# A change to a kernel

A Trainium2 kernel in Tile. Each change is traced through the code before it is run; then its result is given, and at the end why.

## The inputs

The reference program's inputs, by name, type and shape:

~~~text
x: float32 [6250, 256]
src: int32 [100000]
dst: int32 [100000]
edge_type_8: int32 [100000]
L0_gnn_W1: float32 [256, 128]
L0_gnn_b1: float32 [128]
L0_gnn_W2: float32 [128, 256]
L0_gnn_b2: float32 [256]
L0_ffn_router_w: float32 [8, 256]
L0_ffn_w1: float32 [8, 256, 256]
L0_ffn_b1: float32 [8, 256]
L0_ffn_w2: float32 [8, 256, 256]
L0_ffn_b2: float32 [8, 256]
L1_gnn_W: float32 [8, 256, 256]
L1_gnn_attn_src: float32 [8, 32]
L1_gnn_attn_dst: float32 [8, 32]
L1_ffn_Wr: float32 [256, 8]
L1_ffn_br: float32 [8]
L1_ffn_W1: float32 [8, 256, 512]
L1_ffn_b1: float32 [8, 512]
L1_ffn_W2: float32 [8, 512, 256]
L1_ffn_b2: float32 [8, 256]
L1_ffn_gamma: float32 [256]
L1_ffn_beta: float32 [256]
~~~

## The kernel

This version passes the check below. Parts that the changes do not touch are left out, as marked.

~~~python
from contextlib import ExitStack
import concourse.bass as bass
import concourse.tile as tile
from concourse import mybir
from concourse.masks import make_identity
from concourse._compat import with_exitstack
F32 = mybir.dt.float32
FR = mybir.dt.float32r
BF16 = mybir.dt.bfloat16
I32 = mybir.dt.int32
AF = mybir.ActivationFunctionType
ALU = mybir.AluOpType
AX = mybir.AxisListType
ET = mybir.EngineType
PSUM = bass.MemoryType.PSUM
DRAM = bass.MemoryType.DRAM
P = 128
N = 6250
NT = 49
NP = NT * P
D = 256
HID = 128
E = 100000
NB = 784
JB, PB = 7, 112
RECROWS = (NB + 1) * P
R = 8
H = 8
HD = 32
NX = 8
FF = 512
HW = D + H
BIG = 2.0 ** 100
CAP = 977.0
W = 80
GB = 4
NG = NB // GB
NW = NP + W
BB = 16
NBAT = NB // BB
PS = 119
NS = JB * PS
SK = NS // NT
CG = 2
FG = 4
# ... lines 46 to 52 stand in the diff
                        m_wr, m_br, m_w1, m_b1, m_w2, m_b2, m_gamma, m_beta, out):
    nc = tc.nc
    def bcast_row(ap, width):
        return bass.AP(tensor=ap.tensor, offset=ap.offset, ap=[[0, P], [1, width]])
    def gather(dst, table, idx):
        nc.gpsimd.indirect_dma_start(out=dst, out_offset=None, in_=table,
                                     in_offset=bass.IndirectOffsetOnAxis(ap=idx, axis=0))
    def registers(row, engines, high):
        _, vals = nc.values_load_multi_w_load_instructions(
            row, engines=engines, min_val=0, max_val=high,
            skip_runtime_bounds_check_because="clamped where they are computed")
        return vals
    dram = ctx.enter_context(tc.tile_pool(name="dram", bufs=1, space=DRAM))
    rec2 = dram.tile([RECROWS, 4], I32, name="rec2")
    blocks_tab = dram.tile([NB, P * 4], I32, name="blocks_tab")
    xb_tab = dram.tile([NP, D], F32, name="xb_tab")
    g1_tab = dram.tile([NP, HID], F32, name="g1_tab")
    g2_tab = dram.tile([NP, 3 * HID], BF16, name="g2_tab")
    x2_tab = dram.tile([NP, D], F32, name="x2_tab")
    h_tab = dram.tile([NP * R, HW], F32, name="h_tab")
    sdst_tab = dram.tile([NW, 3, R * H], BF16, name="sdst_tab")
    typ_tab = dram.tile([P, NB], F32, name="typ_tab")
    si_tab = dram.tile([P, NB], I32, name="si_tab")
    dloc_tab = dram.tile([P, NB], F32, name="dloc_tab")
    neg_tab = dram.tile([PB, JB * (2 * P + 2)], BF16, name="neg_tab")
    sd_tab = dram.tile([P, NB * H], F32, name="sd_tab")
    const = ctx.enter_context(tc.tile_pool(name="const", bufs=1))
    small = ctx.enter_context(tc.tile_pool(name="small", bufs=2))
    ident = const.tile([P, P], F32, name="ident")
    make_identity(nc, ident)
    identb = const.tile([P, P], BF16, name="identb")
    nc.vector.tensor_copy(identb, ident)
    prow_i = const.tile([P, 1], I32, name="prow_i")
    nc.gpsimd.iota(prow_i, pattern=[[0, 1]], base=0, channel_multiplier=1)
    pcol = const.tile([P, 1], F32, name="pcol")
    nc.vector.tensor_copy(pcol, prow_i)
    colf = const.tile([P, P], F32, name="colf")
    nc.gpsimd.iota(colf.bitcast(I32), pattern=[[1, P]], base=0, channel_multiplier=0)
    nc.vector.tensor_copy(colf, colf.bitcast(I32))
    ones = const.tile([P, P], F32, name="ones")
    nc.vector.memset(ones, 1.0)
    exp_i = const.tile([P, NX], F32, name="exp_i")
    nc.vector.tensor_scalar(exp_i, colf[:, :NX], -float(NX), None, op0=ALU.add)
    col8 = const.tile([P, P, 8], BF16, name="col8")
    nc.vector.tensor_copy(col8, colf[:, :, None].to_broadcast([P, P, 8]))
    base_f = const.tile([P, NG], F32, name="base_f")
    dinv = const.tile([P, NT], F32, name="dinv")
    rounds_i = const.tile([1, 1], I32, name="rounds_i")
    roff0 = const.tile([P, 1], F32, name="roff0")
    one_round = const.tile([P, 1], F32, name="one_round")
    base_i = const.tile([1, NG], I32, name="base_i")
    basef = const.tile([1, NG], F32, name="basef")
    roff = const.tile([P, 1], F32, name="roff")
    def rsqrt_steps(dst, src, eps, n):
        v = small.tile([P, n], F32, name="rs_v", tag=f"rs_v{n}")
        nc.vector.tensor_scalar(v, src, eps, None, op0=ALU.add)
        yield
        s = small.tile([P, n], F32, name="rs_s", tag=f"rs_s{n}")
        y = small.tile([P, n], F32, name="rs_y", tag=f"rs_y{n}")
        nc.vector.tensor_scalar(y.bitcast(I32), v.bitcast(I32), 1, None, op0=ALU.logical_shift_right)
        yield
        nc.vector.tensor_scalar(y.bitcast(I32), y.bitcast(I32), -1.0, float(0x5F3759DF), op0=ALU.mult, op1=ALU.add)
        yield
        for i in range(3):
            nc.vector.tensor_mul(s, y, y)
            yield
            nc.vector.scalar_tensor_tensor(s, s, -0.5, v, op0=ALU.mult, op1=ALU.mult)
            yield
            nc.vector.scalar_tensor_tensor(dst if i == 2 else y, s, 1.5, y, op0=ALU.add, op1=ALU.mult)
            yield
    def rsqrt(dst, src, eps, n):
        for _ in rsqrt_steps(dst, src, eps, n):
            pass
    def layernorm(dsts, tiles):
        n = len(tiles)
        mv = small.tile([P, n, 2], F32, name="ln_mv", tag=f"ln_mv{n}")
        for i, t in enumerate(tiles):
            st = small.tile([P, 6], F32, name="ln_st", bufs=4)
            nc.vector.bn_stats(st, t)
            nc.vector.bn_aggr(mv[:, i, :], st)
# ... lines 133 to 203 left out
                same = ep2.tile([P, P], F32, name="same")
# ... lines 205 to 215 left out
                at = ep2.tile([P, 1], F32, name="at")
# ... lines 217 to 322 left out
        ph = psAB.tile([P, FG, HID], F32, name="ph", tag="ph", bufs=2)
# ... lines 324 to 358 left out
    def conv_groups(groups, wp, pp):
        for g0 in range(groups.start, groups.stop, 16):
            gg = range(g0, min(g0 + 16, groups.stop))
# ... lines 362 to 510 left out
    with tc.tile_pool(name="stage", bufs=2, side="right") as sg:
# ... lines 512 to 522 left out
        mid = sg.tile([3 * NX, 2], F32, name="mid", bufs=1)
        nc.vector.tensor_scalar(mid[:, 0:1], pcol[:3 * NX], float(NX), None, op0=ALU.is_ge)
        nc.vector.tensor_scalar(mid[:, 1:2], pcol[:3 * NX], float(2 * NX), None, op0=ALU.is_lt)
        nc.vector.tensor_mul(mid[:, 0:1], mid[:, 0:1], mid[:, 1:2])
        b2l = sg.tile([3 * NX, D], F32, name="b2l", bufs=1)
        nc.vector.tensor_sub(b2l, b2s, b2h.bitcast(F32))
        nc.vector.tensor_scalar(b2l, b2l, mid[:, 0:1], None, op0=ALU.mult)
        nc.vector.tensor_scalar(mid[:, 1:2], mid[:, 0:1], -1.0, 1.0, op0=ALU.mult, op1=ALU.add)
        nc.vector.scalar_tensor_tensor(e_b2, b2h.bitcast(F32), mid[:, 1:2], b2l, op0=ALU.mult, op1=ALU.add)
# ... lines 532 to 582 left out
    psAB.release()
    def softmax8(wp, dst, src, n):
        m = wp.tile([P, n], F32, name="sm_m", tag=f"sm_m{n}")
        nc.vector.tensor_reduce(m, src, axis=AX.X, op=ALU.max)
        nc.vector.tensor_tensor(dst, src, m[:, :, None].to_broadcast([P, n, NX]), ALU.subtract)
        nc.scalar.activation(dst, dst, AF.Exp)
        nc.vector.tensor_reduce(m, dst, axis=AX.X, op=ALU.add)
        nc.vector.reciprocal(m, m)
        nc.vector.tensor_tensor(dst, dst, m[:, :, None].to_broadcast([P, n, NX]), ALU.mult)
    def top1(wp, src, n, which):
        best = wp.tile([P, n], F32, name="best", tag=f"best{which}_{n}")
        nc.vector.tensor_reduce(best, src, axis=AX.X, op=ALU.max)
        hot = wp.tile([P, n, NX], F32, name="hot", tag=f"hot{which}_{n}")
        nc.vector.tensor_tensor(hot, src, best[:, :, None].to_broadcast([P, n, NX]), ALU.is_equal)
        ex = exp_i[:, None, :].to_broadcast([P, n, NX])
        nc.vector.tensor_tensor(hot, hot, ex, ALU.mult)
        place_ = wp.tile([P, n], F32, name="place_", tag=f"place{which}_{n}")
        nc.vector.tensor_reduce(place_, hot, axis=AX.X, op=ALU.min)
        nc.vector.tensor_tensor(hot, ex, place_[:, :, None].to_broadcast([P, n, NX]), ALU.is_equal)
        return best, hot, place_
    def top2(wp, pr, n):
        b1_, h1_, p1_ = top1(wp, pr, n, 1)
        rest = wp.tile([P, n, NX], F32, name="rest", tag=f"rest{n}")
        nc.vector.scalar_tensor_tensor(rest, h1_, -2.0, pr, op0=ALU.mult, op1=ALU.add)
        b2_, h2_, p2_ = top1(wp, rest, n, 2)
        return (b1_, h1_, p1_), (b2_, h2_, p2_)
    BUFS = {"moe": 2, "rel": 1}
    with tc.tile_pool(name="wC", bufs=2) as wp, tc.tile_pool(name="psC", bufs=1, space=PSUM) as pp:
        for t0 in range(NP, NW, W):
            zpad = wp.tile([W, 3, R * H], BF16, name="zpad", bufs=1)
            nc.vector.memset(zpad, 0.0)
            nc.sync.dma_start(sdst_tab[t0:t0 + W, :, :], zpad)
        state = {"next": 0, "after": []}
        gelu_on = wp.tile([1, 1], F32, name="gelu_on", bufs=1)
        nc.vector.memset(gelu_on, 0.0)
        def idle(steps):
            for _ in range(steps):
                yield
        def one_hot(s):
            oh = wp.tile([P, P, 8], BF16, name="oh", tag="oh", bufs=2)
            nc.vector.tensor_tensor(oh, col8, dst_s[:, None, s:s + 8].to_broadcast([P, P, 8]), ALU.is_equal)
            return oh
        def slots(hi):
            for s in range(state["next"], hi):
                state["next"] = s + 1
                if s % 16 == 0:
                    m = min(16, NS + 7 - s)
                    state["regs"] = registers(off_s[0:1, s:s + m], (ET.DVE,), NP - P)
                if s % 8 == 0:
                    state["now"] = state["oh"] if s else one_hot(0)
                if s % 8 == 4 and s + 4 < NS:
                    state["oh"] = one_hot(s + 4)
                if s % 4 == 0:
                    state["msg"] = wp.tile([P, 4, 3, HID], BF16, name="msg2", tag="msg2", bufs=3)
                msg = state["msg"]
                gather(msg[:, s % 4].rearrange("p s f -> p (s f)"), g2_tab[:, :], src_s[:, s:s + 1])
                pc = pp.tile([P, P], F32, name="pc", tag="pc", bufs=3)
                for i in range(3):
                    nc.tensor.matmul(pc, msg[:, s % 4, i, :], state["now"][:, :, s % 8], start=(i == 0), stop=(i == 2))
                add_up(0)
                state["after"].append((state["regs"][s % 16], pc))
                yield
        def add_up(left):
            while len(state["after"]) > left:
                at, pc = state["after"].pop(0)
                av = acc[:, bass.ds(at, P)]
                nc.vector.tensor_tensor(av, av, pc, ALU.add)
        def features(tiles, n, nm, out_, both=None):
            z = wp.tile([P, CG, D], F32, name="z", tag="nat", bufs=2)
            mv = small.tile([P, n, 2], F32, name="ln_mv", tag=f"ln_mv{n}")
            for i, t in enumerate(tiles):
                st = small.tile([P, 6], F32, name="ln_st", bufs=4)
                nc.vector.bn_stats(st, t)
                nc.vector.bn_aggr(mv[:, i, :], st)
                yield
            rstd = small.tile([P, n], F32, name="ln_rstd", tag=f"ln_rstd{n}")
            off = small.tile([P, n], F32, name="ln_off", tag=f"ln_off{n}")
            yield from rsqrt_steps(rstd, mv[:, :, 1], 1e-5, n)
            nc.vector.scalar_tensor_tensor(off, mv[:, :, 0], -1.0, rstd, op0=ALU.mult, op1=ALU.mult)
            yield
# ... lines 663 to 668 stand in the diff
                for i, t in enumerate(tiles):
                    nc.scalar.activation(both[i], t, AF.Identity, bias=off[:, i:i + 1], scale=rstd[:, i:i + 1])
                    yield
            zt = [wp.tile([P, 2, CG * P], FR, name=f"zt{s}", tag=f"{nm}{s}", bufs=BUFS[nm]) for s in range(2)]
            pz = pp.tile([P, 2, CG * P], F32, name="pz", tag="pz", bufs=1)
            for k in range(2):
                for i in range(n):
                    nc.tensor.transpose(pz[:, k, i * P:(i + 1) * P], z[:, i, k * P:(k + 1) * P], ident)
                yield
            M = n * P
            for k in range(2):
                nc.scalar.activation(zt[0][:, k, :M], pz[:, k, :M], AF.Copy)
                yield
            yield from idle(1)
            for k in range(2):
                nc.vector.tensor_tensor(zt[1][:, k, :M], pz[:, k, :M], zt[0][:, k, :M].bitcast(F32), ALU.subtract)
                yield
            out_[nm] = zt
        def cols(ts2, k, a, b):
            return [t[:, k, a:b] for t in ts2]
        def begin(c):
            k0, n = c["k0"], c["n"]
            c["num"] = registers(perm[0:1, 0, k0:k0 + n], (ET.DVE,), NT - 1)
            c["node"] = registers(perm[0:1, 1, k0:k0 + n], (ET.DVE, ET.Activation, ET.SP), NP - P)
            c["row"] = registers(perm[0:1, 2, k0:k0 + n], (ET.SP,), (NP - P) * R)
            x1 = c["x1"] = wp.tile([P, CG, D], F32, name="x1", tag="x1", bufs=2)
            for i in range(n):
                nc.sync.dma_start(x1[:, i, :], xb_tab[bass.ds(c["node"][i], P), :])
        def chosen_before(c):
            k0, n = c["k0"], c["n"]
            add_up(0)
            if "x1" not in c:
                begin(c)
            num, node, x1 = c["num"], c["node"], c["x1"]
            ag = [wp.tile([P, CG, P], FR, name=f"ag{s}", tag=f"ag{s}", bufs=1) for s in range(2)]
            for i in range(n):
                split(ag[0][:, i, :], ag[1][:, i, :], acc[:, bass.ds(node[i], P)])
                yield
            yield from idle(3)
            for i in range(n):
                py = pp.tile([P, D], F32, name="py", tag="pz", bufs=1)
                product(py, [a[:, i, :] for a in ag], w2)
                yield
                nc.vector.scalar_tensor_tensor(x1[:, i, :], py, dinv[:, bass.ds(num[i], 1)], x1[:, i, :],
                                               op0=ALU.mult, op1=ALU.add)
                yield
            xo = c["xo"] = wp.tile([P, CG, D], F32, name="xo", tag="xo", bufs=3)
            yield from features([x1[:, i, :] for i in range(n)], n, "moe", c, [xo[:, i, :] for i in range(n)])
            zt = c["moe"]
            yield from idle(1)
            pl = pp.tile([P, CG, NX], F32, name="pl", tag="pz", bufs=1)
            for i in range(n):
                for k in range(2):
                    product(pl[:, i, :], cols(zt, k, i * P, (i + 1) * P), [w[:, k, :] for w in rwt], k == 0, k == 1)
            yield
            lg = c["lg"] = wp.tile([P, n, NX], F32, name="lg", tag=f"lg{n}")
            nc.vector.tensor_copy(lg, pl[:, :n, :])
            yield
        def largest(src, n, which):
            best = wp.tile([P, n], F32, name="best", tag=f"best{which}_{n}")
            nc.vector.tensor_reduce(best, src, axis=AX.X, op=ALU.max)
            yield
            hot = wp.tile([P, n, NX], F32, name="hot", tag=f"hot{which}_{n}")
            nc.vector.tensor_tensor(hot, src, best[:, :, None].to_broadcast([P, n, NX]), ALU.is_equal)
            yield
            ex = exp_i[:, None, :].to_broadcast([P, n, NX])
            nc.vector.tensor_tensor(hot, hot, ex, ALU.mult)
            yield
            place_ = wp.tile([P, n], F32, name="place_", tag=f"place{which}_{n}")
            nc.vector.tensor_reduce(place_, hot, axis=AX.X, op=ALU.min)
            yield
            nc.vector.tensor_tensor(hot, ex, place_[:, :, None].to_broadcast([P, n, NX]), ALU.is_equal)
            yield
            return best, hot
        def chosen_after(c):
            if c is not groups[-1]:
                begin(groups[c["i"] + 1])
            n, lg, xo = c["n"], c["lg"], c["xo"]
            pr = wp.tile([P, n, NX], F32, name="pr", tag=f"pr{n}")
            m = wp.tile([P, n], F32, name="sm_m", tag=f"sm_m{n}")
            nc.vector.tensor_reduce(m, lg, axis=AX.X, op=ALU.max)
            yield
            nc.vector.tensor_tensor(pr, lg, m[:, :, None].to_broadcast([P, n, NX]), ALU.subtract)
            yield
            nc.scalar.activation(pr, pr, AF.Exp)
            nc.scalar.activation(gelu_on, gelu_on, AF.Gelu)
            yield from idle(5)
            nc.vector.tensor_reduce(m, pr, axis=AX.X, op=ALU.add)
            yield
            nc.vector.reciprocal(m, m)
            yield
            nc.vector.tensor_tensor(pr, pr, m[:, :, None].to_broadcast([P, n, NX]), ALU.mult)
            yield
            v1, h1 = yield from largest(pr, n, 1)
            nc.vector.scalar_tensor_tensor(pr, h1, -2.0, pr, op0=ALU.mult, op1=ALU.add)
            yield
            v2, h2 = yield from largest(pr, n, 2)
            den = wp.tile([P, n], F32, name="den", tag=f"den{n}")
            nc.vector.tensor_add(den, v1, v2)
            yield
            nc.vector.tensor_scalar(den, den, 1e-12, None, op0=ALU.max)
            yield
            nc.vector.reciprocal(den, den)
            yield
            nc.vector.tensor_mul(v1, v1, den)
            nc.vector.tensor_mul(v2, v2, den)
            yield
            cw = c["cw"] = wp.tile([P, n, NX], F32, name="cw", tag=f"cw{n}")
            nc.vector.tensor_tensor(cw, h1, v1[:, :, None].to_broadcast([P, n, NX]), ALU.mult)
            nc.vector.tensor_tensor(h2, h2, v2[:, :, None].to_broadcast([P, n, NX]), ALU.mult)
            yield
            nc.vector.tensor_add(cw, cw, h2)
            yield
            cw3 = wp.tile([P, n, 3, NX], FR, name="cw3", tag=f"cw3{n}")
            nc.vector.tensor_copy(cw3[:, :, 0:2, :], cw[:, :, None, :].to_broadcast([P, n, 2, NX]))
            yield
            nc.vector.tensor_tensor(cw3[:, :, 2, :], cw, cw3[:, :, 0, :].bitcast(F32), ALU.subtract)
            yield
            yield from idle(2)
            pct = pp.tile([3 * NX, CG * P], F32, name="pct", tag="py", bufs=2)
            for i in range(n):
                nc.tensor.transpose(pct[:, i * P:(i + 1) * P], cw3[:, i].bitcast(F32).rearrange("p s e -> p (s e)"), ident)
            yield
# ... lines 792 to 798 stand in the diff
            yield
            nc.vector.tensor_add(xo[:, :n], xo[:, :n], pb[:, :n])
            yield
        def experts(c):
            n, M, xo, zt, cw = c["n"], c["n"] * P, c["xo"], c["moe"], c["cw"]
            late = []
            def step():
                for w in late:
                    w[0] -= 1
                while late and late[0][0] <= 0:
                    late.pop(0)[1]()
            def first(e, f, g):
                ph = pp.tile([P, CG * P], F32, name="ph", tag="ph", bufs=2)
                for k in range(2):
                    product(ph[:, :M], [w[:, e, k, f * P:(f + 1) * P] for w in e_w1], cols(zt, k, 0, M), k == 0, k == 1)
                gf = wp.tile([P, CG * P], F32, name="gf", tag="gf", bufs=2)
                nc.scalar.activation(gf[:, :M], ph[:, :M], AF.Gelu, bias=e_b1[:, e, f:f + 1])
                nc.scalar.activation(g[0][:, f, :M], gf[:, :M], AF.Copy)
                late.append([2, lambda: nc.vector.tensor_tensor(g[1][:, f, :M], gf[:, :M], g[0][:, f, :M].bitcast(F32),
                                                                ALU.subtract)])
            def second(e, i, g):
                py = pp.tile([P, D], F32, name="py2", tag="py", bufs=2)
                for f in range(2):
                    product(py, cols(g, f, i * P, (i + 1) * P), [w[:, e, f, :] for w in e_w2], f == 0, f == 1)
                late.append([1, lambda: nc.vector.scalar_tensor_tensor(
                    xo[:, i, :], py, cw[:, i, e:e + 1], xo[:, i, :], op0=ALU.mult, op1=ALU.add)])
            before = None
            for e in range(NX + 1):
                g = None
                if e < NX:
                    g = [wp.tile([P, 2, CG * P], FR, name=f"g{s}", tag=f"g{s}") for s in range(2)]
                    for f in range(2):
                        step()
                        first(e, f, g)
                        yield 6 * max(M, P) / 2.4
                if before:
                    for i in range(n):
                        step()
                        second(e - 1, i, before)
                        yield 6 * D / 2.4
                before = g
            step()
            assert not late
            c["done"] = True
        def normed(c):
            assert c["done"]
            xo = [c["xo"][:, i, :] for i in range(c["n"])]
            for i in range(c["n"]):
                nc.sync.dma_start(x2_tab[bass.ds(c["node"][i], P), :], xo[i])
            yield from features(xo, c["n"], "rel", c)
        def relations(c):
            node, row, zt = c["node"], c["row"], c["rel"]
            for i in range(c["n"]):
                zi = [cols(zt, k, i * P, (i + 1) * P) for k in range(2)]
                ps_ = pp.tile([P, 2, R, H], F32, name="ps_", tag="py", bufs=2)
                for k in range(2):
                    product(ps_.rearrange("p s r h -> p (s r h)"), zi[k], cols(wt, k, R * D, NA), k == 0, k == 1)
                yield 6 * P / 2.4
                sc = wp.tile([P, 2, R, H], F32, name="sc", tag="sc", bufs=2)
                so = wp.tile([P, 3, R * H], BF16, name="so", tag="so")
                pd = sc[:, 1].rearrange("p r h -> p (r h)")
                hv = h_tab[bass.ds(row[i], P * R), :].rearrange("(p r) f -> p r f", r=R)
                before = None
                def keep(q, ph):
                    ho = wp.tile([P, 2, HW], F32, name="ho", tag="ho", bufs=3)
                    if q == 0:
                        nc.vector.tensor_copy(sc, ps_)
                    nc.scalar.activation(ho[:, :, :D], ph, AF.Copy)
                    nc.vector.tensor_copy(ho[:, :, D:], sc[:, 0, 2 * q:2 * q + 2, :])
                    nc.sync.dma_start(hv[:, 2 * q:2 * q + 2, :], ho)
                    if q == 1:
                        nc.vector.tensor_copy(so[:, 0, :], pd)
                        nc.vector.tensor_tensor(pd, pd, so[:, 0, :], ALU.subtract)
                    if q == 2:
                        nc.vector.tensor_copy(so[:, 1, :], pd)
                        nc.vector.tensor_tensor(so[:, 2, :], pd, so[:, 1, :], ALU.subtract)
                        nc.sync.dma_start(sdst_tab[bass.ds(node[i], P), :, :], so)
                for q in range(4):
                    ph = pp.tile([P, 2, D], F32, name="phr", tag="ph", bufs=2)
                    for k in range(2):
                        product(ph.rearrange("p r f -> p (r f)"), zi[k], cols(wt, k, q * 512, (q + 1) * 512), k == 0, k == 1)
                        if k == 1:
                            keep(q, ph)
                        yield 3 * 512 / 2.4
        def interleave(parts):
            (main, total), sides = parts[0], [list(s) + [0] for s in parts[1:]]
            at = 0.0
            for cost in main:
                at += cost
                for s in sides:
                    steps, number, lo, hi, done = s
                    due = number * min(max((at / total - lo) / (hi - lo), 0.0), 1.0)
                    while s[4] < due and s[0] is not None:
                        if next(s[0], s) is s:
                            s[0] = None
                        s[4] += 1
            for s in sides:
                if s[0] is not None:
                    for _ in s[0]:
                        pass
        def chain(*gens):
            for g in gens:
                yield from g
        sizes = [1]
        while sum(sizes) < NT - 1:
            sizes.append(min(CG, NT - 1 - sum(sizes)))
        sizes.append(1)
        groups = [dict(i=i, k0=sum(sizes[:i]), n=n) for i, n in enumerate(sizes)]
        ng = len(groups)
        def group_slots(i):
            return slots(SK * (groups[i]["k0"] + groups[i]["n"])) if i < ng else iter(())
        def exp_cost(n):
            return NX * 2 * 6 * n * P / 2.4 + NX * n * 6 * D / 2.4
        def rel_cost(n):
            return n * (6 * P + 4 * 6 * 512) / 2.4
        with tc.manual_schedule(engines={ET.PE, ET.DVE, ET.Activation}):
            for _ in group_slots(0):
                pass
            for i in range(ng + 2):
                ce = groups[i - 1] if 1 <= i <= ng else None
                cr = groups[i - 2] if i >= 2 else None
                ta, tb = exp_cost(ce["n"]) if ce else 0.0, rel_cost(cr["n"]) if cr else 0.0
                nsl = SK * groups[i + 1]["n"] if i + 1 < ng else 0
                if i == 0:
                    def timed():
                        for _ in group_slots(1):
                            yield 1.0
                    interleave([(timed(), float(nsl)), (chosen_before(groups[0]), NCB, 0.0, 0.5),
                                (chosen_after(groups[0]), NCA, 0.5, 1.0)])
                    continue
                def main():
                    if ce:
                        yield from experts(ce)
                    if cr:
                        yield from relations(cr)
                half = ta / (ta + tb)
                sides = []
# ... lines 936 to 942 stand in the diff
                interleave([(main(), ta + tb)] + sides)
    wts.release()
    slot_pool.release()
    acc_pool.release()
    acc_pool = tc.alloc_tile_pool(name="acc3_pool", bufs=1)
    acc = acc_pool.tile([P, 3, NW], F32, name="acc3")
    nc.any.memset(acc, 0.0)
    with tc.tile_pool(name="att1", bufs=1) as fp, \
            tc.tile_pool(name="att", bufs=2) as wp, \
            tc.tile_pool(name="att_ps", bufs=1, space=PSUM) as pp:
        typf = fp.tile([P, NB], F32, name="typf2")
        si_i = fp.tile([P, NB], I32, name="si_i2")
        dloc = fp.tile([P, NB], F32, name="dloc2")
        negf = fp.tile([PB, JB, 2 * P + 2], BF16, name="negf2")
        nc.sync.dma_start(negf.rearrange("p j c -> p (j c)"), neg_tab[:, :])
        for v, tab in ((typf, typ_tab), (si_i, si_tab), (dloc, dloc_tab)):
            nc.sync.dma_start(v, tab[:, :])
        sel = fp.tile([H, 3, P], F32, name="sel")
        for j, (per, base) in enumerate(((HD, 0), (HD, P), (1, 0))):
            si = fp.tile([H, P], I32, name="si", tag="si", bufs=2)
            nc.gpsimd.iota(si, pattern=[[1, P]], base=base, channel_multiplier=-per)
            nc.vector.tensor_scalar(sel[:, j], si, 0.0, None, op0=ALU.is_ge)
            nc.vector.scalar_tensor_tensor(sel[:, j], si, float(per), sel[:, j], op0=ALU.is_lt, op1=ALU.mult)
        of_head = fp.tile([P, H], F32, name="of_head")
        hi_ = fp.tile([P, H], I32, name="hi_")
        nc.gpsimd.iota(hi_, pattern=[[-1, H]], base=H, channel_multiplier=1)
        nc.vector.tensor_scalar(hi_, hi_, H - 1, None, op0=ALU.bitwise_and)
        nc.vector.tensor_scalar(of_head, hi_, 0.0, None, op0=ALU.is_equal)
        of_block = fp.tile([P, BB], F32, name="of_block")
        bi_ = fp.tile([P, BB], I32, name="bi_")
        nc.gpsimd.iota(bi_, pattern=[[-H, BB]], base=0, channel_multiplier=1)
        nc.vector.tensor_scalar(of_block, bi_, 0.0, None, op0=ALU.is_ge)
        nc.vector.scalar_tensor_tensor(of_block, bi_, float(H), of_block, op0=ALU.is_lt, op1=ALU.mult)
        block_rows = fp.tile([PB, PB * H], BF16, name="block_rows")
        nc.vector.tensor_copy(block_rows.rearrange("p (b h) -> p b h", h=H),
                              ident[:PB, :PB, None].to_broadcast([PB, PB, H]))
        wide = [fp.tile([W, 3 * P], F32, name=f"wide{i}") for i in range(3)]
        for w_ in wide:
            nc.vector.memset(w_, 0.0)
        rel = fp.tile([P, R], F32, name="rel")
        nc.vector.scalar_tensor_tensor(rel, colf[:, :R], 1.0, one_round[:, 0:1].to_broadcast([P, R]),
                                       op0=ALU.add, op1=ALU.mult)
        nc.vector.tensor_scalar(rel, rel, -1.0, None, op0=ALU.add)
        last_round = fp.tile([P, 1], F32, name="last_round")
        def one_hot(g):
            oh = wp.tile([P, GB, W], F32, name="oh", tag="oh", bufs=OHS)
            nc.vector.tensor_tensor(oh, colf[:, None, :W].to_broadcast([P, GB, W]),
                                    dloc[:, g * GB:(g + 1) * GB, None].to_broadcast([P, GB, W]), ALU.is_equal)
            return oh
        def target_scores(oh, win, psd):
            pt = pp.tile([W, GB, P], F32, name="pt", tag="pt")
            for b in range(GB):
                nc.tensor.transpose(pt[:, b, :], oh[:, b, :], ident)
            ot = wp.tile([W, GB, P], BF16, name="ot", tag="ot")
            nc.scalar.activation(ot, pt, AF.Copy)
            for b in range(GB):
                for i in range(3):
                    nc.tensor.matmul(psd[:, b, :], ot[:, b, :], win[:, i, :], start=(i == 0), stop=(i == 2))
        def of_relation(dst, psd, mask, n):
            sdm = wp.tile([P, 2 * GB, R, H], F32, name="sdm", tag="sdm")
            nc.vector.tensor_tensor(sdm[:, :n], psd.rearrange("p b (r h) -> p b r h", r=R),
                                    mask[:, :, :, None].to_broadcast([P, n, R, H]), ALU.mult)
            nc.vector.tensor_reduce(dst, sdm[:, :n].rearrange("p b r h -> p b h r"), axis=AX.X, op=ALU.add)
        zs = fp.tile([P, BB * H], F32, name="zs")
        nc.vector.memset(zs, 0.0)
        nc.sync.dma_start(sd_tab.rearrange("p (k c) -> p k c", c=BB * H),
                          zs[:, None, :].to_broadcast([P, NBAT, BB * H]))
        with tc.If(n_rounds > 1):
            first_round(dloc)
            with tc.For_i(0, n_rounds, 1):
                next_round(dloc)
                for g in range(NG):
                    (b_sp,) = registers(base_i[0:1, g:g + 1], (ET.SP,), NP)
                    win = wp.tile([W, 3, R * H], BF16, name="win", tag="win", bufs=8)
                    nc.sync.dma_start(win, sdst_tab[bass.ds(b_sp, W), :, :])
                    psd = pp.tile([P, 2 * GB, R * H], F32, name="psd", tag="psd")
                    target_scores(one_hot(g), win, psd[:, :GB, :])
                    allm = wp.tile([P, GB, R], F32, name="allm", tag="mask")
                    nc.vector.tensor_tensor(allm, typf[:, g * GB:(g + 1) * GB, None].to_broadcast([P, GB, R]),
                                            colf[:, None, :R].to_broadcast([P, GB, R]), ALU.is_equal)
# ... lines 1023 to 1112 left out
                self.ph = pp.tile([H, 2, BB], F32, name="ph", tag="pchain")
# ... lines 1114 to 1233 left out
        def all_batches():
            nc.vector.memset(carry, -BIG)
            table, before = [], None
            for k in range(NBAT):
                before = Batch(k, before)
                for at, part in before.parts():
                    table.append((k * PERIOD + at, len(table), part))
# ... lines 1241 to 1404 left out
                    ph = pp.tile([P, CG * P], F32, name="ph", tag="ph")
# ... lines 1406 to 1415 left out
                py = pp.tile([P, D], F32, name="py", tag="py")
# ... lines 1417 to 1428 left out
def kernel(**inputs):
    import numpy as np
    import concourse.bacc as bacc
    from concourse.bass_utils import run_bass_kernel_spmd
# ... lines 1433 to 1460 left out
    for name, a in arrays.items():
        a = np.ascontiguousarray(a)
        fed[f"in_{name}"] = a
        args.append(nc.dram_tensor(f"in_{name}", a.shape, mybir.dt.from_np(a.dtype), kind="ExternalInput").ap())
    args.append(nc.dram_tensor("out_0", (N, D), F32, kind="ExternalOutput").ap())
# ... lines 1466 to 1469 left out
~~~

## The check

Each version is built for the chip and then run in the instruction-level simulator with its race detector on. The run must end, and the outputs must be finite and agree with the reference within bounds. A version can fail by a data race, a semaphore race, a deadlock, NaN or inf, wrong values, a read of memory that it has not written, or a refusal by the build. The simulator fills memory that was never written with NaN and refuses most reads of bytes that still belong to an earlier tile. Tile gives a tile its slot at its first write; tiles of one tag take their slots in the order in which the code first writes them, while other ready work may be reordered; a deadlock over slots is found when the kernel is built.

## Change 1, to the kernel above

~~~diff
--- before.py
+++ after.py
@@ -46,7 +46,7 @@
 ROWS = 12
 OHS = 14
 INTO = 13.2
-NCB, NCA, NNO = 40, 37, 23
+NCB, NCA, NNO = 44, 40, 24
 @with_exitstack
 def kernel_body(ctx: ExitStack, tc: tile.TileContext, x, rec, g_w1, g_b1, g_w2, g_b2,
                         rw_t, f_w1, f_b1, f_w2, f_b2, a_w, a_wt, a_att,
@@ -663,6 +663,7 @@
             for i, t in enumerate(tiles):
                 nc.scalar.activation(z[:, i, :], t, AF.Identity, bias=off[:, i:i + 1], scale=rstd[:, i:i + 1])
                 yield
+            yield from idle(1)
             if both:
                 nc.vector.tensor_scalar(rstd, rstd, 1.0, None, op0=ALU.add)
                 yield
@@ -792,7 +793,7 @@
             cwt = wp.tile([3 * NX, CG * P], FR, name="cwt", tag="cwt", bufs=1)
             nc.vector.tensor_copy(cwt[:, :n * P], pct[:, :n * P])
             yield
-            yield from idle(1)
+            yield from idle(2)
             pb = pp.tile([P, CG, D], F32, name="pb", tag="py", bufs=2)
             for i in range(n):
                 nc.tensor.matmul(pb[:, i, :], cwt[:, i * P:(i + 1) * P], e_b2, start=True, stop=True)
@@ -936,7 +937,7 @@
                 if i < ng:
                     mid = half + 0.06 if ce and cr else 0.5
                     sides.append((chosen_before(groups[i]), NCB, 0.0, mid - 0.01))
-                    sides.append((chosen_after(groups[i]), NCA, mid, 1.0))
+                    sides.append((chosen_after(groups[i]), NCA, mid, 0.98))
                 sides.append((group_slots(i + 1), nsl, 0.0, 1.0))
                 if ce:
                     sides.append((normed(ce), NNO, half + 0.01, 1.02))
~~~

### Trace

1. Hunks in order.
 - `NCB, NCA, NNO` go from 40, 37, 23 to 44, 40, 24: pacing numbers for `interleave`, no memory.
 - `features` gains `idle(1)` between the `z` activations and the `both` branch. It touches the place of tags `nat`, `pz`, `moe0/1`, `rel0/1`.
 - `chosen_after` has `idle(2)` instead of `idle(1)` between `cwt` and `pb`: tag `py`.
 - `chosen_after` is paced to 0.98 instead of 1.0 when i >= 1.

2. New operands: none. `idle` only yields, so no instruction, shape, index or byte changes. Only the issue order of PE, DVE and Activation under `manual_schedule` moves.

3. Do the counts fit? `features` with n=2 and no `both`: 2 + 12 + 1 + 2 + 1 + 2 + 2 + 1 + 2 = 25 yields. NNO is 24; the old pair was 24 and 23, and the tail loop `for _ in s[0]: pass` drains the rest. `chosen_before`: 2 + 3 + 4 + 28 + 3 = 40, plus one ending call, 41 <= 44. `chosen_after`: 37 plus the ending call, 38 <= 40. All are consumed.

4. Could `chosen_after` start before `chosen_before` has set `c["lg"]`? Its lo is `mid`, the other's hi is `mid - 0.01`. Once `at/total` passes `mid`, the earlier side is due 44 calls and is served first. At i=0 both bounds are 0.5, and the list order serves `chosen_before` first. Ordered.

5. Tag `rel`, bufs=1, is the tight one: `normed(ce)` writes a new `zt` while `relations(cr)` reads the old. For n=2 on both: ta 20480, tb 10880, total 31360, half 0.653, lo 0.663. The first `zt[0]` write is call 21. At 30080 (0.9592) due is 19.9, so 20 calls. At 30720 (0.9796) due is 21.3, so 22 calls. Both Activation writes are therefore issued before PE's q=3, k=1 product and must wait for it. Does that product need anything behind them on Activation? Its `phr` slot was q=1's, freed by `keep(1)`'s copy, issued much earlier. Its `zi` is old data. No cycle. Previously the first write was already issued at 30080 (due 19.08, call 20), so it has moved later.

6. The sharpest case is i=25: ce n=1, cr n=2, total 21120, half 0.485. Here `zt[0]`, k=0 is call 19. At 19200 (0.9091, after q=2, k=0) due is 18.9, so it is issued then, ahead of `keep(2)` on Activation. q=3 needs q=1's slot, not q=2's, so PE still reaches q=3, k=1. At 20480 due is 21.7, so call 22 places the `zt[1]` subtraction on DVE before that product; the product waits on nothing later on DVE. It closes through `bufs=2` of `ph` and the early `keep(1)`.

7. i=2 (cr n=1, total 25920): at 25280 due is 19.1, 20 calls; the write comes after the last product. i=26 (total 15680): at 15040 due is 19.9, 20 calls; the writes precede only q=3, k=1. Same closure as step 5.

8. Tag `py`, bufs=2, holds `pct`, `pb`, `py2`, `ps_`. A cycle needs `pb` and its add issued while no slot can free. For i=3, `pct` is call 32, beyond 0.713 + 0.775*0.267 = 0.920, while the second `ps_` is read by `keep(0)` near 0.857. At i=25 the figures are 0.882 and about 0.82. At i=2 `pct` comes at 0.951, with `ps_` long read.

9. i=1 has experts only, total 10240. At 8960 due is 31.25, so `pct` is issued. At 9600, after `py2` of expert 6, calls 33 to 37 issue: `cwt`, two idles, `pb`, the add. The late `py2` reader comes after the add, but `pb` can take `pct`'s slot, freed by `nc.vector.tensor_copy(cwt...)` earlier on DVE. `py2` of expert 6 had the slot freed by expert 5's late read. No cycle.

10. Tag `pz`, bufs=1: `pl` is read by the last call of `chosen_before`, no later than about half+0.06. `normed` reaches its transposes at call 19, beyond 0.92 for n=2. `nat`, bufs=2, and the `ln_*` statistics have the same distance.

11. Values: `x1`, `xo`, `cw` have the same producers and consumers. The `rstd + 1` still follows the `z` activations. `cw` and the `pb` add are finished before the next `experts`, since sides drain. `assert c["done"]` is kept by lo = half + 0.01, unchanged.

12. The lines left out of `split`, `product` and the pool setup are not altered. The riskiest access is the new `rel` tile's write ahead of the last relation product. It is closed by `phr` having two buffers and `keep(1)` being issued before it. A pass is forecast.

Verdict before the run: it passes the check (chance of passing: 90 in 100).

### Result

The version passed the check.

## Why change 1 passed

A near version deadlocked:

~~~text
DeadlockException: Deadlock detected!
Tile zt0_15742 (needed by I-15762, InstActivation from kernel.py::681) is waiting for a slot of tag 'rel0' of pool 'wC' (bufs=1); all of that tag's slots are held by zt0_14794.
Tile phr_15814 (needed by I-15815, InstMatmult from kernel.py::145) is waiting for a slot of tag 'ph' of pool 'psC' (bufs=2); all of that tag's slots are held by phr_15749, phr_15786.
Tile msg2_16171 (needed by I-16174, InstDMACopy from kernel.py::58) is waiting for a slot of tag 'msg2' (without tag= or offset=, a tile's tag is its name) of pool 'wC' (bufs=3); all of that tag's slots are held by msg2_15818, msg2_15929, msg2_16078.
[cut]
~~~

From that version to this one:

~~~diff
--- before.py
+++ after.py
@@ -47,5 +47,5 @@
 OHS = 14
 INTO = 13.2
-NCB, NCA, NNO = 52, 48, 32
+NCB, NCA, NNO = 44, 40, 24
 @with_exitstack
 def kernel_body(ctx: ExitStack, tc: tile.TileContext, x, rec, g_w1, g_b1, g_w2, g_b2,
@@ -938,5 +938,5 @@
                     mid = half + 0.06 if ce and cr else 0.5
                     sides.append((chosen_before(groups[i]), NCB, 0.0, mid - 0.01))
-                    sides.append((chosen_after(groups[i]), NCA, mid, 1.0))
+                    sides.append((chosen_after(groups[i]), NCA, mid, 0.98))
                 sides.append((group_slots(i + 1), nsl, 0.0, 1.0))
                 if ce:
~~~

The weakest place is the new `rel0` tile (`bufs=1`), which `normed(ce)` writes on Activation while `relations(cr)` still reads the old one. With `tag="ph", bufs=2`, q=3 needs q=1's slot, freed by the Activation copy in `keep(1)`. So the write may be issued only after `keep(1)` of the last tile.

For two groups with n=2 (total 31360, lo 0.6631) the first write is call 21. With `NNO` 24, 20 calls are issued at 30080 and 22 at 30720, after q=3, k=0. At i=25 it is call 19, at 19200, still behind `keep(1)`.

With 32, due at 27520 is 19.2, so 20 calls; at 28160, between q=1's two products, it is 21.06, so 22 calls. The write then stands ahead of `keep(1)`'s copy. This fits the message: `zt0_15742` waits on `zt0_14794`, and `phr_15814` (likely q=3) waits on `phr_15749` and `phr_15786` (likely q=1 and q=2), while q=3 must still read the old `zt`. The `msg2` wait is likely downstream.

The deciding rule comes from the code (tags, bufs, manual issue order) and the message; the skill pages' in-order Activation queue agrees. The 0.98 bound does not pace `normed`.

On a chip. No chip run of this version is shown, and a pass in the simulator leaves that open.

The trace in hindsight. The forecast was right. Steps 5 and 6 decided it: they place the `rel0` write behind `keep(1)` and name the two `phr` buffers as what lets the last product run. Recounted, 19.9 and 21.3 at 30080 and 30720, 18.9 and 21.7 at i=25, and the lengths 25, 40 and 37 all hold. The pass settles the build's slot doubts of steps 8 to 10. Nothing rested on left-out lines beyond `split` and `product` being unchanged. The trace did not state how much larger `NNO` could be before the cycle closes.

To carry over. When a pacing count or an idle step changes under a manual schedule, find the main step at which each write to a `bufs=1` tag is issued, and check that it stays behind every same-engine copy that frees a slot which the old tile's remaining readers need.
